# A change to a kernel

A Trainium2 kernel in Tile for eight cores. Each change is traced through the code before it is run; then its result is given, and at the end why.

## The inputs

From the reference program:

~~~python
kernel_name = 'mk_prb_d1_jaxref_r2_cb913a'
_drawn_inputs = setup_float32
def setup_float32(seed: int=0):
    np.random.seed(seed)
    _w = jnp.asarray
    def _L0_attn_setup():
        import jax, jax.numpy as jnp
        import numpy as np
        D_EMB = 512
        D_ATTN = 512
        NUM_HEADS = 16
        HEAD_DIM = D_ATTN // NUM_HEADS
        SEQ = 1024
        BS = 2
        key = jax.random.key(0)
        ks = jax.random.split(key, 6)
        s = 1.0 / np.sqrt(D_EMB)
        return {'x': jax.random.normal(ks[0], (BS, SEQ, D_EMB), dtype=jnp.float32), 'W_q': jax.random.uniform(ks[1], (D_ATTN, D_EMB), jnp.float32, -s, s), 'W_k': jax.random.uniform(ks[2], (D_ATTN, D_EMB), jnp.float32, -s, s), 'W_v': jax.random.uniform(ks[3], (D_ATTN, D_EMB), jnp.float32, -s, s), 'W_o': jax.random.uniform(ks[4], (D_ATTN, D_ATTN), jnp.float32, -s, s), 'b_o': jax.random.uniform(ks[5], (D_ATTN,), jnp.float32, -s, s)}
    _L0_attn_in = _L0_attn_setup()
    def _L0_ffn_setup():
        import jax, jax.numpy as jnp
        import numpy as np
        DIM = 512
        def _reference_tuple_inner(x, W_r, W_k, W_v, mu_r, mu_k):
            B, T, C = x.shape
            x_prev = jnp.concatenate([jnp.zeros((B, 1, C), x.dtype), x[:, :-1, :]], axis=1)
            xr = mu_r * x + (1.0 - mu_r) * x_prev
            xk = mu_k * x + (1.0 - mu_k) * x_prev
            r = jax.nn.sigmoid(jnp.einsum('btc,dc->btd', xr, W_r))
            k = jnp.einsum('btc,dc->btd', xk, W_k)
            k_act = jnp.square(jax.nn.relu(k))
            out = r * jnp.einsum('btc,dc->btd', k_act, W_v)
            new_state = x[:, -1, :]
            return (out, new_state)
        key = jax.random.key(0)
        ks = jax.random.split(key, 6)
        B, T, C = (8, 1024, DIM)
        x = jax.random.normal(ks[0], (B, T, C), dtype=jnp.float32)
        s = 1.0 / np.sqrt(C)
        W_r = jax.random.uniform(ks[1], (C, C), jnp.float32, -s, s)
        W_k = jax.random.uniform(ks[2], (C, C), jnp.float32, -s, s)
        W_v = jax.random.uniform(ks[3], (C, C), jnp.float32, -s, s)
        mu_r = jax.random.uniform(ks[4], (C,), jnp.float32)
        mu_k = jax.random.uniform(ks[5], (C,), jnp.float32)
        return {'x': x, 'W_r': W_r, 'W_k': W_k, 'W_v': W_v, 'mu_r': mu_r, 'mu_k': mu_k}
    _L0_ffn_in = _L0_ffn_setup()
    _d = {'L0_attn_x': _L0_attn_in['x'], 'L0_attn_W_q': _L0_attn_in['W_q'], 'L0_attn_W_k': _L0_attn_in['W_k'], 'L0_attn_W_v': _L0_attn_in['W_v'], 'L0_attn_W_o': _L0_attn_in['W_o'], 'L0_attn_b_o': _L0_attn_in['b_o'], 'L0_ffn_W_r': _L0_ffn_in['W_r'], 'L0_ffn_W_k': _L0_ffn_in['W_k'], 'L0_ffn_W_v': _L0_ffn_in['W_v'], 'L0_ffn_mu_r': _L0_ffn_in['mu_r'], 'L0_ffn_mu_k': _L0_ffn_in['mu_k']}
    _x0 = _d['L0_attn_x']
    _d['L0_attn_x'] = jax.random.normal(jax.random.fold_in(jax.random.key(0), 1), (4, 2048, 512), dtype=_x0.dtype)
    del _x0
    return _d
def setup_float32(seed=0):
    import zlib
    import numpy as np
    out = dict(_drawn_inputs(seed))
    spreads = {}
    factors = {'L0_attn_W_q': 6.755, 'L0_attn_W_k': 6.449, 'L0_ffn_W_r': 3.158, 'L0_ffn_mu_r': 6.455}
    for name, (base, spread) in spreads.items():
        noise = np.random.default_rng([zlib.crc32(name.encode()), seed]).standard_normal(out[name].shape)
        drawn = base * np.exp(spread * noise) if base else spread * noise
        out[name] = jnp.asarray(drawn.astype(out[name].dtype))
    for name, factor in factors.items():
        out[name] = (out[name] * factor).astype(out[name].dtype)
    return out
def setup_inputs():
    return {k: jnp.asarray(v).astype(jnp.bfloat16) for k, v in setup_float32(0).items()}
~~~

## The kernel

This version passes the check below. Parts that the changes do not touch are left out, as marked.

~~~python
import types
import numpy as np
import ml_dtypes
import concourse.bass as bass
from concourse import mybir
from concourse.libnrt import PhysicalAddress, get_dma_mask_from_physical, logical_to_physical_core_id
from concourse.kernels.custom_comms.operand import DstId, remote_transfer
BF = mybir.dt.bfloat16
F32 = mybir.dt.float32
I32 = mybir.dt.int32
OP = mybir.AluOpType
ACTF = mybir.ActivationFunctionType
SCALE = float(1.0 / np.sqrt(32.0))
SHIFT = 45.0
def input_shard_spec():
    return {}
def bits(mask):
    return [e for e in range(16) if mask >> e & 1]
def kernel(tc, ins, outs):
    nc = tc.nc
    x, out = ins["L0_attn_x"], outs[0]
    xf = x[:, :, :].rearrange("b t c -> (b t) c")
# ... lines 23 to 25 left out
    half = pid % 2
    ident_d = nc.inline_tensor(np.eye(128, dtype=ml_dtypes.bfloat16), name="ident_d")
    km = np.zeros((128, 2), np.float32)
    for p in range(128):
        km[p, (p // 32) % 2] = 1.0
    km_d = nc.inline_tensor(km, name="km_d")
    mm = np.zeros((128, 512), np.float32)
    for p in range(128):
        mm[p, 384 + p + 1:] = -1e9
    mm_d = nc.inline_tensor(mm, name="mm_d")
    tm = np.where(np.arange(128)[:, None] > np.arange(128)[None, :], -1e9, 0.0).astype(ml_dtypes.bfloat16)
    hm = np.zeros((128, 2, 2, 128), ml_dtypes.bfloat16)
    for r in range(128):
        for z in range(2):
# ... lines 40 to 44 left out
    with contextlib.ExitStack() as st:
        sb = st.enter_context(tc.sbuf_pool(name="sb", bufs=1))
        wk = st.enter_context(tc.sbuf_pool(name="wk", bufs=2))
        pp = st.enter_context(tc.sbuf_pool(name="pp", bufs=6))
        wn = st.enter_context(tc.sbuf_pool(name="wn", bufs=3))
        ps_s = st.enter_context(tc.psum_pool(name="ps_s", bufs=2))
        ps_a = st.enter_context(tc.psum_pool(name="ps_a", bufs=1))
        ps_m = st.enter_context(tc.psum_pool(name="ps_m", bufs=2))
        def T(shape, dt, name):
            return sb.tile(shape, dt, name=name)
        ET = mybir.EngineType
# ... lines 56 to 60 left out
        QT = T([128, 2, 2048], BF, "QT")
        KV2 = [T([128, 2, 2048], BF, "KA"), T([128, 2, 2048], BF, "KB")]
        V = T([128, 16, 8, 33], BF, "V")
        wcols = lambda n: 512 if n in "orkv" else 256
        WT = {n: T([128, 4, wcols(n)], BF, "wt" + n) for n in "QKVorkv"}
        mur = T([128, 2, 4], BF, "mu")
# ... lines 67 to 73 left out
        LO, HI = slice(0, 64), slice(64, 128)
        ROW = [LO, HI]
        xin = {c: wk.tile([128, 4, 512], BF, name=f"xin{c}", tag="xin") for c in (1, 0, 2, 3)}
        wnat = {}
        def wload(n, name, eng, own=None):
            if own is not None:
                w = wn.tile([128, 2, 512], BF, name="wn" + n, tag="wn")
                src = ins[name][bass.ds(own * 256, 256), :]
            else:
                w = wn.tile([128, 4, 512], BF, name="wn" + n, tag="wn")
                src = ins[name][:, :]
            eng.dma_start(out=w[:], in_=src.rearrange("(n p) c -> p n c", p=128))
            wnat[n] = w
        apid = nc.scalar.partition_id()
        ahalf = apid % 2
        xr4 = lambda c: xf[bass.ds(b0 + c * 512, 512), :].rearrange("(n p) c -> p n c", p=128)
        xoff = [0, 2, 4, 6, 7]
        nc.vector.memset(zer[:], 0.0)
# ... lines 92 to 105 left out
        def load_late():
            for c in (2, 3):
                nc.sync.dma_start(out=xin[c][:], in_=xr4(c))
            for i, name in enumerate(["L0_ffn_mu_r", "L0_ffn_mu_k"]):
                nc.sync.dma_start(out=mur[:, i, :], in_=ins[name][:].rearrange("(n p) -> p n", p=128))
            nc.sync.dma_start(out=bo[:], in_=ins["L0_attn_b_o"][:].unsqueeze(0).to_broadcast([128, 512]))
            for t, (q0, n) in zip(xoff, blocks):
                nc.sync.dma_start(out=xb[:, t:t + n // 256, :], in_=xf[bass.ds(b0 + half * (n // 2) + q0, n // 2), :].rearrange("(n p) c -> p n c", p=128))
        post = []
        def misc(shape, dt=F32):
            return ps_m.tile(shape, dt, name="misc", tag="misc")
        def evac(o, i, eng=None):
            if eng == "act":
                nc.scalar.copy(out=o, in_=i)
            elif eng == "post":
                post.append(lambda: nc.scalar.copy(out=o, in_=i))
            else:
                nc.vector.tensor_copy(o, i)
        def mm(z, o, lhsT, rhs, start, stop):
            nc.tensor.matmul(o, lhsT=lhsT, rhs=rhs, start=start, stop=stop, skip_group_check=True, tile_position=(64 * z, 0))
        def big(o, lhsT, rhs, start, stop):
            nc.tensor.matmul(o, lhsT=lhsT, rhs=rhs, start=start, stop=stop, skip_group_check=True)
        def wt_units(n, eng=None):
            cols = wcols(n)
            step = 1024 // cols
            def u(k0):
                m = misc([128, step, cols], BF)
                for kk in range(step):
                    for a in range(cols // 128):
                        nc.tensor.transpose(m[:, kk, a * 128:(a + 1) * 128], wnat[n][:, a, (k0 + kk) * 128:(k0 + kk + 1) * 128], ident[:])
                evac(WT[n][:, k0:k0 + step, :], m[:], eng)
            return [lambda k0=k0: u(k0) for k0 in range(0, 4, step)]
        def prep_units(c, eng=None):
            mv = wk.tile([128, 4, 2], F32, name="mv", tag="mv")
            rs = wk.tile([128, 4], F32, name="rs", tag="rs")
            xn = wk.tile([128, 4, 512], BF, name="xn", tag="xn")
            def stats(t):
                s6 = wk.tile([128, 6], F32, name="s6", tag="s6")
                nc.vector.bn_stats(s6[:], xin[c][:, t, :])
                nc.vector.bn_aggr(mv[:, t, :], s6[:])
            def rstd():
                v = wk.tile([128, 4], F32, name="v", tag="rv")
                y = wk.tile([128, 4], F32, name="y", tag="ry")
                a = wk.tile([128, 4], F32, name="a", tag="ra")
                nc.vector.tensor_scalar(v[:], mv[:, :, 1], 1e-5, None, OP.add)
                yi, vi = y[:].bitcast(I32), v[:].bitcast(I32)
                nc.vector.tensor_scalar(yi, vi, 1, None, OP.logical_shift_right)
                nc.vector.tensor_scalar(yi, yi, -1, 0x5F3759DF, OP.mult, OP.add)
                for it in range(2):
                    nc.vector.tensor_tensor(a[:], y[:], y[:], OP.mult)
                    nc.vector.scalar_tensor_tensor(a[:], a[:], -0.5, v[:], OP.mult, OP.mult)
                    o = rs if it == 1 else y
                    nc.vector.scalar_tensor_tensor(o[:], a[:], 1.5, y[:], OP.add, OP.mult)
            def norm(t):
                nc.vector.tensor_scalar(xn[:, t, :], xin[c][:, t, :], mv[:, t, 0:1], rs[:, t:t + 1], OP.subtract, OP.mult)
            def tr(t2, engs=(None, None)):
                m = misc([128, 4, 256], BF)
                for k in range(4):
                    for tt in range(2):
                        nc.tensor.transpose(m[:, k, tt * 128:(tt + 1) * 128], xn[:, 2 * t2 + tt, k * 128:(k + 1) * 128], ident[:])
                p0 = 2 + c * 512 + t2 * 256
                for h, e in enumerate(engs):
                    evac(xnT[:, 2 * h:2 * h + 2, p0:p0 + 256], m[:, 2 * h:2 * h + 2], e)
            def proj(n, g, eng=eng):
                m = misc([128, 512])
                p0 = 2 + c * 512
                for k in range(4):
                    big(m[:], WT[n][:, k, g * 128:(g + 1) * 128], xnT[:, k, p0:p0 + 512], k == 0, k == 3)
                sl = slice(c * 512, c * 512 + 512)
                if n == "Q":
                    evac(QT[:, g, sl], m[:], eng)
                else:
                    kt = wk.tile([128, 512], BF, name="kt", tag="kt")
                    evac(kt[:], m[:], "act" if eng == "act" else None)
                    for v in range(2):
                        nc.vector.tensor_scalar(KV2[v][:, g, sl], kt[:], kmask[:, v:v + 1], None, OP.mult)
            def vproj(t2, eng=eng):
                m = misc([128, 2, 8, 32])
                for tt in range(2):
                    p0 = 2 + c * 512 + (2 * t2 + tt) * 128
                    for k in range(4):
                        big(m[:, tt].rearrange("p h d -> p (h d)"), xnT[:, k, p0:p0 + 128], WT["V"][:, k, :], tt == 0 and k == 0, k == 3)
                evac(V[:, 4 * c + 2 * t2:4 * c + 2 * t2 + 2, :, 0:32], m[:], eng)
            return types.SimpleNamespace(stats=stats, rstd=rstd, norm=norm, tr=tr, proj=proj, v=vproj)
        def max_units():
            us = []
            cn = wn.tile([128, 4, 4, 128], BF, name="cn", tag="wn")
            cm = wk.tile([128, 4, 4, 2], F32, name="cm", tag="cm", bufs=1)
            us.append(lambda: nc.gpsimd.memset(cn[:], 0.0))
            for p in range(4):
                g, v = p // 2, p % 2
                for qts in ((0, 2), (1,), (3,)):
                    def u(p=p, g=g, v=v, qts=qts):
                        b = [misc([128, 512]) for _ in range(2)]
                        o = 0
                        for qt in qts:
                            nk = (qt + 1) * 128
                            for z in range(2):
                                mm(z, b[z][:, o:o + nk], QT[ROW[z], g, qt * 128:qt * 128 + 128], KV2[v][ROW[z], g, 0:nk], o == 0, True)
                            o += nk
                        for z in range(2):
                            o = 0
                            for qt in qts:
                                nk = (qt + 1) * 128
                                j = wk.tile([128, 512], BF, name="j", tag="junk", bufs=1)
                                nc.vector.tensor_tensor_reduce(j[:, 0:nk], b[z][:, o:o + nk], cmask[:, 512 - nk:512], 1.0, -3e38, OP.add, OP.max, accum_out=cm[:, p, qt, z:z + 1])
                                o += nk
                    us.append(u)
            def u2(p0):
                for p in (p0, p0 + 1):
                    nc.vector.tensor_scalar(cn[:, p, :, 0:65:64], cm[:, p, :, :], -1.0, None, OP.mult)
                m = misc([128, 2, 4, 128], BF)
                for p in range(2):
                    for qt in range(4):
                        nc.tensor.transpose(m[:, p, qt, :], cn[:, p0 + p, qt, :], ident[:])
                evac(crow[:, p0:p0 + 2, :], m[:].rearrange("q p t r -> q p (t r)"))
            us.append(lambda: u2(0))
            us.append(lambda: u2(2))
            return us
        F_t = {}
        def ffn_units(bi):
# ... lines 227 to 229 left out
            xo = wk.tile([128, 4, 260], BF, name="xo", tag="xo")
            d = wk.tile([128, 4, 256], BF, name="d", tag="d", bufs=1)
            xx = [wk.tile([128, 4, 256], BF, name=f"xx{i}", tag=f"xx{i}") for i in range(2)]
            ka = wk.tile([128, 4, 256], BF, name="ka", tag="ka")
            th = wk.tile([128, 2, 512], F32, name="th", tag="th", bufs=1)
            Ft = wk.tile([128, 2, 512], BF, name="Ft", tag="Ft", bufs=4)
            F_t[bi] = Ft
            def load():
                nc.sync.dma_start(out=xo[:, :, 0:no + 1], in_=xnT[:, :, bass.ds(half * no + (q0 + 1), no + 1)])
            def diff(k):
                nc.gpsimd.tensor_tensor(d[:, k, 0:no], xo[:, k, 0:no], xo[:, k, 1:no + 1], OP.subtract)
            def mix(i, k):
                nc.vector.tensor_scalar(xx[i][:, k, 0:no], d[:, k, 0:no], omu[:, i, k:k + 1], None, OP.mult)
                nc.gpsimd.tensor_tensor(xx[i][:, k, 0:no], xx[i][:, k, 0:no], xo[:, k, 1:no + 1], OP.add)
            def bias(t, h):
                sl = slice(256 * h, 256 * h + 256)
                nc.gpsimd.tensor_tensor(xb[:, xoff[bi] + t, sl], xb[:, xoff[bi] + t, sl], bo[:, sl], OP.add)
            def rproj(t):
                m = misc([128, 512])
                for k in range(4):
                    big(m[:], xx[0][:, k, t * 128:(t + 1) * 128], WT["r"][:, k, :], k == 0, k == 3)
                post.append(lambda: nc.scalar.activation(th[:, t, :], m[:], ACTF.Tanh, scale=0.5))
            def kproj(h):
# ... lines 253 to 258 left out
                kr = wk.tile([128, 4, 256], BF, name="kr", tag="kr")
# ... lines 260 to 269 left out
        def consts():
            nc.vector.tensor_scalar(omu[:], mur[:], -1.0, 1.0, OP.mult, OP.add)
        CT = [wk.tile([128, 2, 2, n // 2], BF, name=f"ct{i}", tag="ct") for i, (q0, n) in enumerate(blocks)]
        CX = [T([128, 2, 2, n // 2], BF, f"cx{i}") for i, (q0, n) in enumerate(blocks)]
        OO = [wk.tile([128, n // 256, 512], BF, name=f"oo{i}", tag="oo") for i, (q0, n) in enumerate(blocks)]
        OG = [nc.dram_tensor(f"og{i}", [128, 8, n // 256, 512], BF) if i < 3 else T([128, 8, n // 256, 512], BF, f"og{i}") for i, (q0, n) in enumerate(blocks)]
        with tc.collective(replica_groups=[list(range(8))], shared_outs=[t[:] for t in CX] + [t[:, :, :, :] for t in OG], sems=10) as cc:
            sx, sg = cc.sems[:5], cc.sems[5:]
            def exch(bi):
# ... lines 279 to 288 left out
                cc.wait_inc(sx[bi], 16, acquire=[CX[bi][:]], expected_ns=1500)
            def gather(bi):
                q0, n = blocks[bi]
                for arm in tc.SwitchCoreId([mybir.EngineType.Pool, mybir.EngineType.SP], n=512):
                    ps = arm.pa.phys
                    me = arm.logical % 8
                    pd = logical_to_physical_core_id(arm.logical - me, arm.node_id_4, trn_type="TRN2")
                    sel = bits(get_dma_mask_from_physical(ps, pd))[:8]
                    cc.remote_dma(OG[bi][:, me, :, :], OO[bi][:], remote_sem=sg[bi], pid=PhysicalAddress.from_phys(pd).pnc, routing_id=arm.pa.rid, dma_engine_mask=sum(1 << e for e in sel))
                    if me == 0:
                        cc.wait_inc(sg[bi], 64, acquire=[OG[bi][:, :, :, :]])
                        ov = of.rearrange("(b r) c -> b r c", b=4)[:, q0:q0 + n, :].rearrange("b (h t p) c -> p b h t c", h=2, p=128)
                        for b in range(4):
                            nc.sync.dma_start(out=ov[:, b], in_=OG[bi][:, 2 * b:2 * b + 2, :, :])
            ctxs = {}
            def ctr(bi):
                q0, n = blocks[bi]
                nq, no = n // 128, n // 2
                ctx = ctxs[bi]
                m = misc([128, 2, 2, no], BF)
                for e in range(nq):
                    for g in range(2):
                        hf, off = divmod(e * 128, no)
                        nc.tensor.transpose(m[:, hf, g, off:off + 128], ctx[:, e, g * 128:(g + 1) * 128], ident[:])
                evac(CT[bi][:], m[:])
                exch(bi)
            def oproj(bi, t):
                m = misc([128, 512])
                for k in range(4):
                    big(m[:], CX[bi][:, k // 2, k % 2, t * 128:(t + 1) * 128], WT["o"][:, k, :], k == 0, k == 3)
                nc.vector.tensor_tensor(OO[bi][:, t, :], m[:], F_t[bi][:, t, :], OP.add)
            ck = dict(pe=0.0, act=0.0, dve=0.0, pool=0.0)
            banks = [0.0, 0.0]
            end = {}
            units = []
            LAT = 130.0
            def add(name, fn, deps=(), pe=1052.0, mode=128, chain=(), nb=1, pre=0.0):
                units.append(types.SimpleNamespace(name=name, fn=fn, deps=list(deps), pe=pe, mode=mode, chain=list(chain), nb=nb, pre=pre))
            def ready(u):
                return max([0.0] + [end[d] + l for d, l in u.deps]) if all(d in end for d, l in u.deps) else 1e18
            def issue(u):
                t0 = ck["pe"]
                u.fn()
                units.remove(u)
                t = ready(u)
                if u.pre:
                    t = ck["dve"] = max(ck["dve"], t) + u.pre
                    t += LAT
                if u.pe:
                    for _ in range(u.nb):
                        t = max(t, banks.pop(0))
                    t = max(ck["pe"], t) + u.pe + (217.0 if u.mode == 128 else 0.0)
                    ck["pe"] = t
                free = None
                for e, d in u.chain:
                    t = ck[e] = max(ck[e], t + LAT) + d
                    free = free or t + LAT
                if u.pe:
                    banks.extend([free] * u.nb)
                end[u.name] = t + LAT
                return ck["pe"] - t0
            def pick(only=None):
                for u in [u for u in units if not u.pe]:
                    e = u.chain[0][0] if u.chain else None
                    if only is not None and u.name not in only:
                        continue
                    if e is None:
                        if ready(u) <= ck["pe"]:
                            issue(u)
                    elif ck[e] <= ck["pe"] + 300.0 and ready(u) <= max(ck["pe"], ck[e]):
                        issue(u)
                for u in units:
                    if only is not None and u.name not in only:
                        continue
                    if u.pe and ready(u) <= ck["pe"] + 100.0 and max(banks[:u.nb]) <= ck["pe"] + 300.0 and (not u.pre or ck["dve"] <= ck["pe"]):
                        return u
                return None
            def force(names):
                any(n not in end for n in names) and print('DBGF', round(ck['pe']/1000,1), [n for n in names if n not in end])
                only = set(names)
                for u in reversed(units):
                    if u.name in only:
                        only.update(d for d, l in u.deps)
                while any(n not in end for n in names):
                    u = pick(only)
                    if u:
                        issue(u)
                    else:
                        ck["pe"] += 100.0
                    flush()
            def flush():
                while post:
                    post.pop(0)()
            def make_steps(bi):
                q0, n = blocks[bi]
                nkt = (q0 + n) // 128
                order = list(range(q0 // 128, nkt)) + list(range(q0 // 128))
                w = 512 // n
                order = [tuple(order[a:a + w]) for a in range(0, len(order), w)]
                return [(bi, p, i, i == order[0], i == order[-1]) for p in range(4) for i in order]
            S, acc, Pt, tS, tP = {}, {}, {}, {}, {}
            sfree, accf = [0.0, 0.0], [0.0]
            def geo(st):
                q0, n = blocks[st[0]]
                tiles = []
                for j, kt in enumerate(st[2]):
                    lo = max(0, kt * 128 - q0)
                    tiles.append((kt, lo, j * n - (lo if j else 0), kt * 128 >= q0))
                return q0, n, tiles, tiles[0][1], tiles[-1][2] + n
            def cost(cols):
                return max(25.0, cols / 1.95)
            def sstep(st):
                bi, p, ks, first, last = st
                q0, n, tiles, lo0, hi0 = geo(st)
                exact = q0 == 0
                g, v = p // 2, p % 2
                m = ps_s.tile([128, 2, 512], F32, name="S", tag="S")
                S[st] = m
                t = max(ck["pe"], sfree.pop(0))
                for a, (i, lo, cb, dia) in enumerate(tiles):
                    for z in range(2):
                        mm(z, m[:, z, cb + lo:cb + n], KV2[v][ROW[z], g, i * 128:(i + 1) * 128], QT[ROW[z], g, q0 + lo:q0 + n], a == 0, not exact)
                    t += cost(n - lo)
                    if exact:
                        if dia:
                            for k in range(2):
                                w = 64 + 64 * k
                                for z in range(2):
                                    mm(z, m[:, z, lo:lo + w], hmask[ROW[z], 0, k, :], hmask[ROW[z], 1, k, 0:w], False, False)
                                t += cost(w)
                        for z in range(2):
                            mm(z, m[:, z, lo:n], ones[ROW[z], :], crow[ROW[z], p, q0 + lo:q0 + n], False, True)
                        t += cost(n - lo)
                ck["pe"] = t
                tS[st] = t + LAT
            def expstep(st):
                bi, p, ks, first, last = st
                q0, n, tiles, lo0, hi0 = geo(st)
                exact = q0 == 0
                P = pp.tile([128, 2, 512], BF, name="P", tag="P")
                Pt[st] = P
                nc.scalar.activation(P[:, :, lo0:hi0], S.pop(st)[:, :, lo0:hi0], ACTF.Exp, bias=(0.0 if exact else -SHIFT), scale=SCALE)
                if not exact:
                    for i, lo, cb, dia in tiles:
                        if dia:
                            d = P[:, :, cb + lo:cb + lo + 128]
                            nc.gpsimd.affine_select(d, d, [[0, 2], [1, 128]], OP.is_ge, 0.0, base=0, channel_multiplier=-1)
                ex = 2 * (hi0 - lo0) / 1.2 + 51.0
                ck["act"] = max(ck["act"], tS.pop(st)) + ex
                sfree.append(ck["act"] + LAT)
                tP[st] = ck["act"] + LAT
                if not exact:
                    for _ in [d for d in tiles if d[3]]:
                        ck["pool"] = max(ck["pool"], tP[st]) + 350.0
                        tP[st] = ck["pool"] + LAT
                return ex
            def pvstep(st):
                bi, p, ks, first, last = st
                q0, n, tiles, lo0, hi0 = geo(st)
                nq = n // 128
                g, v = p // 2, p % 2
                P = Pt.pop(st)
                if bi not in ctxs:
                    ctxs[bi] = wk.tile([128, 4, 256], BF, name="ctx", tag="ctx")
                ctx = ctxs[bi]
                if first:
                    acc[p] = [ps_a.tile([128, 4, 2, 33], F32, name=f"acc{z}", tag=f"acc{z}") for z in range(2)]
                t = max(ck["pe"], tP.pop(st), accf[0] if first else 0.0)
                for a, (i, lo, cb, dia) in enumerate(tiles):
                    for e in range(lo // 128, nq):
                        t += 50.0
                        for hh in range(2):
                            for z in range(2):
                                mm(z, acc[p][z][:, e, hh, :], P[ROW[z], hh, cb + e * 128:cb + (e + 1) * 128], V[ROW[z], i, 4 * g + v + 2 * hh, :], first and a == 0 and e == lo // 128 and hh == 0, last)
                if last:
                    t1 = wk.tile([128, 4, 2, 33], F32, name="t1", tag="t1")
                    t2 = wk.tile([128, 4, 2, 33], F32, name="t2", tag="t2")
                    rl = wk.tile([128, 4, 2], F32, name="rl", tag="rl")
                    nc.vector.tensor_copy(t1[:, 0:nq], acc[p][1][:, 0:nq])
                    nc.vector.tensor_tensor(t2[:, 0:nq], acc[p][0][:, 0:nq], t1[:, 0:nq], OP.add)
                    nc.vector.tensor_copy(lall[:, bi, p, 0:nq, :], t2[:, 0:nq, :, 32])
                    nc.vector.reciprocal(rl[:, 0:nq], lall[:, bi, p, 0:nq, :])
                    for hh in range(2):
                        h = 4 * g + v + 2 * hh
                        nc.vector.tensor_tensor(ctx[:, 0:nq, h * 32:h * 32 + 32], t2[:, 0:nq, hh, 0:32], rl[:, 0:nq, hh:hh + 1].to_broadcast([128, nq, 32]), OP.mult)
                    d = max(ck["dve"], t + LAT)
                    accf[0] = d + 250.0 * nq / 2 + LAT * 2
                    ck["dve"] = d + 700.0 + 190.0 * nq
                    if p == 3:
                        end[f"ctx{bi}"] = ck["dve"] + LAT
                ck["pe"] = t
            def spin(n):
                b = misc([128, 512])
                for _ in range(n):
                    big(b[:, 0:256], zer[:, 0:128], zer[:, 0:256], True, True)
            with tc.manual_schedule(engines={ET.PE, ET.Activation, ET.DVE}):
                spin(18)
                p1 = prep_units(1, "act")
                p0 = prep_units(0, 'post')
                for t in range(4):
                    p1.stats(t)
                for n in "QK":
                    for u in wt_units(n, "act"):
                        u()
                p1.rstd()
                spin(12)
                for t2 in range(2):
                    p1.norm(2 * t2)
                    p1.norm(2 * t2 + 1)
                    p1.tr(t2, (None, "act"))
                p0.stats(0)
                p1.proj("Q", 0)
# ... lines 501 to 503 left out
                p0.stats(3)
                for u in wt_units("V", "act"):
                    u()
                p0.rstd()
                for t in range(4):
                    p0.norm(t)
            with tc.manual_schedule(engines={ET.PE, ET.Activation, ET.DVE, ET.Pool}):
                load_late()
                p1.v(0)
                p1.v(1)
                end["n01"] = 0.0
                end["n03"] = 500.0
                end["tr11"] = 0.0
                def add_ln(c, pu, dep=()):
                    for t in range(4):
                        add(f"s{c}{t}", lambda t=t: pu.stats(t), dep, pe=0.0, chain=[("dve", 750.0)])
                    add(f"rs{c}", pu.rstd, [(f"s{c}3", 0)], pe=0.0, chain=[("dve", 1700.0)])
                    for t in range(4):
                        add(f"n{c}{t}", lambda t=t: pu.norm(t), [(f"rs{c}", 0)], pe=0.0, chain=[("dve", 323.0)])
                def add_tr(c, pu):
                    for t2 in range(2):
                        add(f"tr{c}{t2}", lambda t2=t2: pu.tr(t2), [(f"n{c}{2 * t2 + 1}", 0)], pe=856.0, chain=[("dve", 670.0)])
                def add_p(c, pu, what):
                    for w in what.split():
                        fn = (lambda w=w: pu.v(int(w[1]))) if w[0] == "V" else (lambda w=w: pu.proj(w[0], int(w[1])))
                        add(f"{w}{c}", fn, [(f"tr{c}1", 0)], chain=[("dve", 598.0), ("dve", 526.0)] if w[0] == "K" else [("act", 478.0)])
                def add_w(n, name, dep):
                    add(f"L{n}", lambda: wload(n, name, nc.sync), dep, pe=0.0)
                    for k, u in enumerate(wt_units(n)):
                        add(f"w{n}{k}", u, [(f"L{n}", 4000)], pe=856.0, chain=[("dve", 598.0)])
                prevf = [None]
                def add_fl(bi, dep=[]):
                    f = ffn_units(bi)
                    q0 = blocks[bi][0]
                    c = q0 // 512
                    old = [(f"fr{prevf[0]}0", 0), (f"fk{prevf[0]}0", 0)] if prevf[0] is not None else []
                    prevf[0] = bi
                    add(f"fl{bi}", f.load, [(f"tr{c}1", 2000)] + ([(f"tr{c - 1}1", 2000)] if c and q0 % 512 == 0 else []) + old + dep, pe=0.0)
                    for k in range(4):
                        add(f"fd{bi}{k}", lambda k=k: f.diff(k), [(f"fl{bi}", 3000)], pe=0.0, chain=[("pool", 623.0)])
                    for i in range(2):
                        for k in range(4):
                            add(f"f{'mn'[i]}{bi}{k}", lambda i=i, k=k: f.mix(i, k), [(f"fd{bi}{k}", 0), ("consts", 0)], pe=0.0, chain=[("dve", 196.0), ("pool", 623.0)])
                    for t in range(f.nt):
                        for h in range(2):
                            add(f"fb{bi}{t}{h}", lambda t=t, h=h: f.bias(t, h), [(f"fn{bi}3", 0)], pe=0.0, chain=[("pool", 623.0)])
                    return f
                def add_f(bi, f):
                    for t in range(f.nt):
                        add(f"fr{bi}{t}", lambda t=t: f.r(t), [(f"fm{bi}3", 0), ("wr1", 0)], chain=[("act", 478.0)])
                    for h in range(f.nk):
                        add(f"fk{bi}{h}", lambda h=h: f.k(h), [(f"fn{bi}3", 0), ("wk1", 0)], chain=[("dve", 602.0), ("dve", 335.0)])
                    for t in range(f.nt):
                        add(f"fv{bi}{t}", lambda t=t: f.v(t), [(f"fk{bi}{f.nk - 1}", 0), (f"fr{bi}{t}", 0), (f"fb{bi}{t}1", 0), ("wv1", 0)], chain=[("dve", 602.0), ("pool", 1246.0)])
                def add_ctr(bi):
                    add(f"ctr{bi}", lambda: ctr(bi), [(f"ctx{bi}", 0)], pe=856.0 * blocks[bi][1] / 512, chain=[("dve", 598.0)])
                def add_o(bi):
                    nt = blocks[bi][1] // 256
                    for t in range(nt):
                        add(f"o{bi}{t}", lambda t=t: oproj(bi, t), [(f"ctr{bi}", 5500), (f"fv{bi}{t}", 0), ("wo1", 0)], chain=[("dve", 602.0)])
                    add(f"g{bi}", lambda: gather(bi), [(f"o{bi}{nt - 1}", 0)], pe=0.0)
                mx = max_units()
                def add_mx(k, dep):
                    add(f"mx{k}", mx[k], [(dep, 0)], pe=[263.0, 131.0, 263.0][(k - 1) % 3], mode=64, chain=[("dve", [1340.0, 670.0, 1204.0][(k - 1) % 3])], nb=2)
                add_tr(0, p0)
                add_p(0, p0, "K0 V0 V1")
                p2 = prep_units(2, "post")
                add_ln(2, p2)
                add("mx0", mx[0], pe=0.0, chain=[("pool", 1000.0)])
                add("Q1b", lambda: p1.proj("Q", 1, "post"), chain=[("act", 478.0)])
                add("K1b", lambda: p1.proj("K", 1, "post"), chain=[("dve", 598.0), ("dve", 526.0)])
                add_p(0, p0, "K1")
                add_tr(2, p2)
                add_p(2, p2, "K0 Q0 V0 V1 K1 Q1")
                add("consts", consts, [("V12", 0)], pe=0.0, chain=[("dve", 80.0)])
                add_w("r", "L0_ffn_W_r", [("V10", 4000)])
                add_w("k", "L0_ffn_W_k", [("V10", 6000)])
                f0 = add_fl(0, [("V12", 0)])
                add_ctr(0)
                add_p(0, p0, "Q0")
                add_w("v", "L0_ffn_W_v", [("wr1", 0)])
                for k in range(1, 7):
                    add_mx(k, "Q00")
                    if k == 2:
                        add_p(0, p0, "Q1")
                p3 = prep_units(3)
                add_ln(3, p3, [("Q10", 0)])
                add("mx13", mx[13], [("mx6", 0)], pe=856.0, chain=[("dve", 598.0)], pre=250.0)
                add_w("o", "L0_attn_W_o", [("wk1", 0)])
                add_f(0, f0)
                for k in range(7, 13):
                    add_mx(k, "Q10")
                add_o(0)
                add("mx14", mx[14], [("mx12", 0)], pe=856.0, chain=[("dve", 598.0)], pre=250.0)
                add_tr(3, p3)
                f1 = add_fl(1)
                add_ctr(1)
# ... lines 601 to 613 left out
                add_f(4, f4)
                need = {1: ["Q02", "K02", "V12"], 2: ["mx13", "ctr0"], 3: ["K03", "Q03", "V13", "ctr1"], 4: ["ctr2"]}
                allst = [s for b in range(5) for s in make_steps(b)]
                EVERY = [900.0, 900.0, 1500.0, 1400.0, 1400.0]
                def before(st):
                    bi, p, i, first, last = st
                    if bi == 0 and i[0] < 4:
                        force(["K00"])
                    elif p == 2 and first:
                        force({0: ["Q1b", "K1b", "K10"], 1: ["K12", "Q12"], 2: ["mx14"], 3: ["K13", "Q13"], 4: []}[bi])
                    elif p == 0 and first and bi:
                        force(need[bi])
                pend = []
                hold = [0]
                def pv_one():
                    st = pend.pop(0)
                    if st[0] == 0 and st[2][0] < 4:
                        force(["V10"])
                    pvstep(st)
                sstep(allst[0])
                since = 0.0
                for k, st in enumerate(allst):
                    if k + 1 < len(allst):
                        before(allst[k + 1])
                    since += expstep(st)
                    if st[3]: print('DBG', st, {k:round(v/1000,1) for k,v in ck.items()}, [u.name for u in units][:8])
                    flush()
                    pend.append(st)
                    for _ in range(2):
                        if pend and (len(pend) >= 5 or max(tP[pend[0]], accf[0] if pend[0][3] else 0.0) <= ck["pe"] + 50.0):
                            pv_one()
                    if k + 1 < len(allst):
                        sstep(allst[k + 1])
                    if len(pend) >= 3 and max(tP[pend[0]], accf[0] if pend[0][3] else 0.0) <= ck["pe"] + 50.0:
                        pv_one()
                    while True:
                        u = pick()
                        if not u or (since < EVERY[st[0]] and ck["act"] - ck["pe"] < 0.6 * u.pe):
                            break
                        if since >= EVERY[st[0]]:
                            since = 0.0
                        issue(u)
                while pend:
                    pv_one()
                force([u.name for u in units])
                ctr(4)
                oproj(4, 0)
                gather(4)
~~~

## The check

Each version is built for the chip and then run in the instruction-level simulator with its race detector on. The run must end, and the outputs must be finite and agree with the reference within bounds. A version can fail by a data race, a semaphore race, a deadlock, NaN or inf, wrong values, a read of memory that it has not written, or a refusal by the build. The simulator fills memory that was never written with NaN and refuses most reads of bytes that still belong to an earlier tile. Tile gives a tile its slot at its first write; tiles of one tag take their slots in the order in which the code first writes them, while other ready work may be reordered; a deadlock over slots is found when the kernel is built. The race detector takes semaphore waits and drains, with what follows from them, as order. Queue order serves between TensorE's matmuls and transposes, except in the row-tile case below; on another engine it does not order a compute instruction's write after an earlier compute instruction's read, whatever the distance. It also counts as data races, when nothing orders them, two engines on one PSUM bank and 32-partition quadrant, reads included; two matmuls from different row tiles of one tiling mode into one bank and quadrant; and two Pool instructions in which different Q7 cores both read or both write the same 16 partitions, the cores being counted from each operand's start partition. A wait on an engine's compute instruction covers its earlier compute instructions. Most reads of SBUF or PSUM bytes last written under another tensor's name are refused, padding included.

## Change 1, to the kernel above

~~~diff
--- before.py
+++ after.py
@@ -47,9 +47,8 @@
         wk = st.enter_context(tc.sbuf_pool(name="wk", bufs=2))
         pp = st.enter_context(tc.sbuf_pool(name="pp", bufs=6))
         wn = st.enter_context(tc.sbuf_pool(name="wn", bufs=3))
-        ps_s = st.enter_context(tc.psum_pool(name="ps_s", bufs=2))
+        ps_s = st.enter_context(tc.psum_pool(name="ps_s", bufs=3))
         ps_a = st.enter_context(tc.psum_pool(name="ps_a", bufs=1))
-        ps_m = st.enter_context(tc.psum_pool(name="ps_m", bufs=2))
         def T(shape, dt, name):
             return sb.tile(shape, dt, name=name)
         ET = mybir.EngineType
@@ -112,8 +111,27 @@
             for t, (q0, n) in zip(xoff, blocks):
                 nc.sync.dma_start(out=xb[:, t:t + n // 256, :], in_=xf[bass.ds(b0 + half * (n // 2) + q0, n // 2), :].rearrange("(n p) c -> p n c", p=128))
         post = []
+        pair, paired = [None, 0], [False]
+        ring, ptr, cur, wait = [0.0] * 3, [0], [0], [0.0]
+        def slot(name):
+            cur[0] = ptr[0] % 3
+            wait[0] = ring[cur[0]]
+            ptr[0] += 1
+            return ps_s.tile([128, 2, 512], F32, name=name, tag="S")
         def misc(shape, dt=F32):
-            return ps_m.tile(shape, dt, name="misc", tag="misc")
+            if pair[0] is None or pair[1] == 2:
+                pair[:] = [slot("misc"), 0]
+            v = pair[0][:, pair[1], :]
+            pair[1] += 1
+            if not paired[0]:
+                pair[0] = None
+            if dt == BF:
+                v = v.bitcast(BF)
+            v = v[:, 0:int(np.prod(shape[1:]))]
+            names = "abc"[:len(shape) - 1]
+            if len(names) == 1:
+                return v
+            return v.rearrange(f"p ({' '.join(names)}) -> p {' '.join(names)}", **dict(zip(names, shape[1:])))
         def evac(o, i, eng=None):
             if eng == "act":
                 nc.scalar.copy(out=o, in_=i)
@@ -318,7 +336,6 @@
                     big(m[:], CX[bi][:, k // 2, k % 2, t * 128:(t + 1) * 128], WT["o"][:, k, :], k == 0, k == 3)
                 nc.vector.tensor_tensor(OO[bi][:, t, :], m[:], F_t[bi][:, t, :], OP.add)
             ck = dict(pe=0.0, act=0.0, dve=0.0, pool=0.0)
-            banks = [0.0, 0.0]
             end = {}
             units = []
             LAT = 130.0
@@ -328,6 +345,10 @@
                 return max([0.0] + [end[d] + l for d, l in u.deps]) if all(d in end for d, l in u.deps) else 1e18
             def issue(u):
                 t0 = ck["pe"]
+                if u.nb == 2:
+                    pair[0] = None
+                first = pair[0] is None or pair[1] == 2
+                wait[0] = 0.0
                 u.fn()
                 units.remove(u)
                 t = ready(u)
@@ -335,16 +356,14 @@
                     t = ck["dve"] = max(ck["dve"], t) + u.pre
                     t += LAT
                 if u.pe:
-                    for _ in range(u.nb):
-                        t = max(t, banks.pop(0))
-                    t = max(ck["pe"], t) + u.pe + (217.0 if u.mode == 128 else 0.0)
+                    t = max(ck["pe"], t, wait[0]) + u.pe + (217.0 if u.mode == 128 and first else 0.0)
                     ck["pe"] = t
                 free = None
                 for e, d in u.chain:
                     t = ck[e] = max(ck[e], t + LAT) + d
                     free = free or t + LAT
                 if u.pe:
-                    banks.extend([free] * u.nb)
+                    ring[cur[0]] = max(0.0 if first else ring[cur[0]], free)
                 end[u.name] = t + LAT
                 return ck["pe"] - t0
             def pick(only=None):
@@ -360,7 +379,7 @@
                 for u in units:
                     if only is not None and u.name not in only:
                         continue
-                    if u.pe and ready(u) <= ck["pe"] + 100.0 and max(banks[:u.nb]) <= ck["pe"] + 300.0 and (not u.pre or ck["dve"] <= ck["pe"]):
+                    if u.pe and ready(u) <= ck["pe"] + 100.0 and (ring[ptr[0] % 3] <= ck["pe"] + 300.0 or not u.pe) and (not u.pre or ck["dve"] <= ck["pe"]):
                         return u
                 return None
             def force(names):
@@ -387,7 +406,7 @@
                 order = [tuple(order[a:a + w]) for a in range(0, len(order), w)]
                 return [(bi, p, i, i == order[0], i == order[-1]) for p in range(4) for i in order]
             S, acc, Pt, tS, tP = {}, {}, {}, {}, {}
-            sfree, accf = [0.0, 0.0], [0.0]
+            sslot, accf = {}, [0.0]
             def geo(st):
                 q0, n = blocks[st[0]]
                 tiles = []
@@ -402,9 +421,11 @@
                 q0, n, tiles, lo0, hi0 = geo(st)
                 exact = q0 == 0
                 g, v = p // 2, p % 2
-                m = ps_s.tile([128, 2, 512], F32, name="S", tag="S")
+                pair[0] = None
+                m = slot("S")
+                sslot[st] = cur[0]
                 S[st] = m
-                t = max(ck["pe"], sfree.pop(0))
+                t = max(ck["pe"], wait[0])
                 for a, (i, lo, cb, dia) in enumerate(tiles):
                     for z in range(2):
                         mm(z, m[:, z, cb + lo:cb + n], KV2[v][ROW[z], g, i * 128:(i + 1) * 128], QT[ROW[z], g, q0 + lo:q0 + n], a == 0, not exact)
@@ -435,7 +456,7 @@
                             nc.gpsimd.affine_select(d, d, [[0, 2], [1, 128]], OP.is_ge, 0.0, base=0, channel_multiplier=-1)
                 ex = 2 * (hi0 - lo0) / 1.2 + 51.0
                 ck["act"] = max(ck["act"], tS.pop(st)) + ex
-                sfree.append(ck["act"] + LAT)
+                ring[sslot.pop(st)] = ck["act"] + LAT
                 tP[st] = ck["act"] + LAT
                 if not exact:
                     for _ in [d for d in tiles if d[3]]:
@@ -614,7 +635,7 @@
                 add_f(4, f4)
                 need = {1: ["Q02", "K02", "V12"], 2: ["mx13", "ctr0"], 3: ["K03", "Q03", "V13", "ctr1"], 4: ["ctr2"]}
                 allst = [s for b in range(5) for s in make_steps(b)]
-                EVERY = [900.0, 900.0, 1500.0, 1400.0, 1400.0]
+                EVERY = [1100.0, 1700.0, 1900.0, 1900.0, 1900.0]
                 def before(st):
                     bi, p, i, first, last = st
                     if bi == 0 and i[0] < 4:
@@ -630,29 +651,40 @@
                     if st[0] == 0 and st[2][0] < 4:
                         force(["V10"])
                     pvstep(st)
-                sstep(allst[0])
+                paired[0] = True
+                for st in allst[:2]:
+                    before(st)
+                    sstep(st)
                 since = 0.0
+                def pv_ready():
+                    return pend and max(tP[pend[0]], accf[0] if pend[0][3] else 0.0) <= ck["pe"] + 50.0
                 for k, st in enumerate(allst):
-                    if k + 1 < len(allst):
-                        before(allst[k + 1])
                     since += expstep(st)
                     if st[3]: print('DBG', st, {k:round(v/1000,1) for k,v in ck.items()}, [u.name for u in units][:8])
                     flush()
                     pend.append(st)
                     for _ in range(2):
-                        if pend and (len(pend) >= 5 or max(tP[pend[0]], accf[0] if pend[0][3] else 0.0) <= ck["pe"] + 50.0):
+                        if len(pend) >= 5 or pv_ready():
                             pv_one()
-                    if k + 1 < len(allst):
-                        sstep(allst[k + 1])
-                    if len(pend) >= 3 and max(tP[pend[0]], accf[0] if pend[0][3] else 0.0) <= ck["pe"] + 50.0:
-                        pv_one()
                     while True:
                         u = pick()
-                        if not u or (since < EVERY[st[0]] and ck["act"] - ck["pe"] < 0.6 * u.pe):
+                        if not u or (since < 2 * EVERY[st[0]] and ring[ptr[0] % 3] - ck["pe"] < 0.8 * u.pe):
                             break
-                        if since >= EVERY[st[0]]:
-                            since = 0.0
                         issue(u)
+                        since -= EVERY[st[0]] * u.pe / 1052.0
+                        u = pick()
+                        if pair[0] is not None and pair[1] == 1 and u and u.nb == 1:
+                            issue(u)
+                            since -= EVERY[st[0]] * u.pe / 1052.0
+                        pair[0] = None
+                        flush()
+                        if pv_ready():
+                            pv_one()
+                    if k + 2 < len(allst):
+                        before(allst[k + 2])
+                        sstep(allst[k + 2])
+                    if len(pend) >= 3 and pv_ready():
+                        pv_one()
                 while pend:
                     pv_one()
                 force([u.name for u in units])
~~~

### Trace

1. The diff, hunk by hunk.
 - Pools: `ps_s` goes from 2 to 3 bufs and `ps_m` goes away. An S tile is `[128, 2, 512]` F32, two banks.
 - `misc`: returns one bank of a tag "S" tile, reshaped or bitcast. With `paired[0]` true, two calls share a tile. `slot` counts `ptr` over a model `ring` of three.
 - `banks` is removed. `issue` resets `pair` for `nb == 2` and waits on `ring`.
 - `pick`: the test on `banks` becomes `ring[ptr[0] % 3] <= ck["pe"] + 300.0`.
 - `sfree` becomes `sslot` and `ring`, in `sstep` and `expstep`.
 - `EVERY` grows to 1100 to 1900.
 - Main loop: two `sstep` calls run ahead, and units are issued in pairs under a new break test, before `before(allst[k + 2])`.

2. PSUM space. Three S slots of two banks make 6. `acc0` and `acc1` are 4·2·33·4 = 1056 bytes each, padded to one bank, so 2 more. The total is 8 of 8 banks, and it fits.

3. Views from `misc`. `pair[0][:, v, :]` is 512 F32, 2 KiB, one bank. For BF the bitcast gives 1024 elements. `[128, 4, 256]`, `[128, 2, 4, 128]` and `[128, step, cols]` with `step = 1024 // cols` each use 1024; `[128, 2, 8, 32]` in F32 uses 512. The names "abc" do not collide with "p". All operands remain inside one bank.

4. Does pairing put two engines on one bank? Unit A fills bank 0 and is evacuated while unit B fills bank 1. The banks differ. For `nb == 2` (the `mx` units) `pair[0] = None` comes first, so `b[0]` with row tile 0 takes bank 0 and `b[1]` with row tile 64 takes bank 1. The Trainium skill makes a collision a matter of bank and quadrant, and different row tiles stay in different banks here. `start` also clears only the bank it writes, so a neighbour's group survives.

5. Can slots deadlock? At the first write of S(k+2), S(k+1) still awaits its exp. A misc pair has its `post` copies flushed in code before that: `flush()` follows the issue in the loop and in `force`. So at most one earlier S tile has accessors later in code, and a third slot comes back from an evacuation already traced. P tiles: `pend` holds at most 4 after the pops, against 6 bufs. With slots handed out as they come free, there is no cycle.

6. What order of units does the new loop produce? `fn()` is traced when `issue` runs, so the model clock decides code order, and code order decides which data a reader gets. The `blocks` line is left out, but `xoff` gives sizes 512, 512, 512, 256, 256. The first block must start at 512: `before` tests `i[0] < 4` for block 0, p1 is prepared first, and the exact block (`q0 == 0`) needs `mx13` at `need[2]`. So the order for block 0 is 4, 5, 6, 7, 0, 1, 2, 3, with one key tile per step.

7. Start of the loop, by hand. All clocks and `ring` are 0.
 - `before(allst[0])` and `before(allst[1])` force nothing (tiles 4 and 5, p = 0, bi = 0).
 - `sstep(0)`: 512/1.95 = 262.6, pe = 262.6, tS = 392.6.
 - `sstep(1)`: lo = 128, 384/1.95 = 196.9, pe = 459.5, tS = 589.5.

8. Trip k = 0. exp costs 1024/1.2 + 51 = 904.3, so act = 1296.9 and the slot of S(0) is free at 1426.9. `since` = 904.3. tP becomes 1906.9 after the Pool mask, so no PV runs. `pick` issues `s20` and returns `tr00` (ready 0, third ring entry 0). The break test: `since < 2 * EVERY[0]` is 904.3 < 2200, and `ring - pe` = 0 − 459.5 is below 0.8·856 = 684.8. Both hold, so the loop breaks and `tr00` is not issued. `sstep(2)`: 131.3, pe = 590.8. In the earlier version `since` 904.3 was not below 900, so `tr00` was issued here.

9. Trip k = 1. act = 1987.9, the slot of S(1) is free at 2117.9, `since` = 1595.3. `pick` issues `s21`. The next ring entry is S(0)'s, 1426.9, and 1426.9 <= 890.8 is false, so every PE unit is refused and `pick` returns None. `sstep(3)` waits to 1426.9 and adds 65.6: pe = 1492.5.

10. Trip k = 2. exp adds 477.7, `since` = 2073. PV of step 0 needs 1906.9 <= 1542.5, false, and `pend` is 3. `pick` issues `s22`; the next entry is 2117.9 against 1792.5, so again no PE unit. Then `before(allst[4])`, whose tile is 0, calls `force(["K00"])`. No transpose unit of chunk 0 has been issued.

11. What does that `force` issue? `only` starts as {K00}. Going back through `units`, K00 adds its one dependency, `[(f"tr{c}1", 0)]`, which is tr01, and tr01 adds n03. `tr00` is nobody's dependency. `pick(only)` skips every name outside `only`, so tr01 and then K00 are traced while tr00 is still in `units`.

12. Effect. `proj("K", 0)` for c = 0 reads `xnT[:, k, p0:p0 + 512]`, columns 2 to 513. tr01 writes columns 258 to 513; columns 2 to 257 belong to tr00, which comes later. Tile orders a later write after this read and not the reverse. Nothing printed writes these columns before; p1 wrote chunk 1, from 514 on. Lines 67 to 73 and 92 to 105 are left out, and a memset of all of `xnT` there would turn NaN into wrong values. Otherwise the matmul reads NaN-filled SBUF, and `KV2[v][:, 0, 0:256]` becomes NaN; the mask multiply by 0 keeps NaN. `sstep(4)` and exp carry it into P and the accumulators.

13. Does a second place fail likewise? `force(["V10"])` pulls in tr01 but not V00, while PV of tiles 0 and 1 reads the V tiles that V00 writes. Whether V00 is issued by then depends on later trips; the same weakness, not needed for the verdict.

14. Weighing. The PSUM total, views, banks and slots hold. The fault is certain from the model clock: the stricter issue rule leaves `tr00` unissued when K00 is forced, and the dependency list does not name it. K00 reads never-written columns of `xnT`, first showing as NaN in the K projection of chunk 0. A report as an unwritten read, or wrong values after an unseen memset, is less likely. The forecast is failure by NaN.

Verdict before the run: it produces NaN or inf (chance of passing: 5 in 100).

### Result

The version read memory that it had not written, or went out of bounds.

~~~text
concourse.bass_interp.WorkerFailure: Worker process crashed during simulation: 1 (exit code 1), 2 (exit code 1), 3 (exit code 1), 4 (exit code 1), 5 (exit code 1), 6 (exit code 1), 7 (exit code 1), 8 (exit code 1)
Worker 1 raised RuntimeError: Attempt to read data for sbuf tensor xnT_118 (id: 10) accessed memory that's partially uninitialized
(The other workers' errors are in this exception's `raised`, and on stderr.)
~~~

## Trying a fix

Steps 11 and 12 found this fault: xnT_118 is the `xnT` whose columns 2 to 257 `tr00` had not yet written when K00 was forced. Step 13's V00 gap, and like gaps in the s, n and mx units, need order-only dependencies, which `force` follows.

~~~diff
--- before.py
+++ after.py
@@ -538,15 +538,15 @@
                 def add_ln(c, pu, dep=()):
                     for t in range(4):
-                        add(f"s{c}{t}", lambda t=t: pu.stats(t), dep, pe=0.0, chain=[("dve", 750.0)])
+                        add(f"s{c}{t}", lambda t=t: pu.stats(t), list(dep) + ([(f"s{c}{t - 1}", -1e9)] if t else []), pe=0.0, chain=[("dve", 750.0)])
                     add(f"rs{c}", pu.rstd, [(f"s{c}3", 0)], pe=0.0, chain=[("dve", 1700.0)])
                     for t in range(4):
-                        add(f"n{c}{t}", lambda t=t: pu.norm(t), [(f"rs{c}", 0)], pe=0.0, chain=[("dve", 323.0)])
+                        add(f"n{c}{t}", lambda t=t: pu.norm(t), [(f"rs{c}", 0)] + ([(f"n{c}{t - 1}", -1e9)] if t else []), pe=0.0, chain=[("dve", 323.0)])
                 def add_tr(c, pu):
                     for t2 in range(2):
-                        add(f"tr{c}{t2}", lambda t2=t2: pu.tr(t2), [(f"n{c}{2 * t2 + 1}", 0)], pe=856.0, chain=[("dve", 670.0)])
+                        add(f"tr{c}{t2}", lambda t2=t2: pu.tr(t2), [(f"n{c}{2 * t2 + 1}", 0)] + ([(f"tr{c}0", -1e9)] if t2 else []), pe=856.0, chain=[("dve", 670.0)])
                 def add_p(c, pu, what):
                     for w in what.split():
                         fn = (lambda w=w: pu.v(int(w[1]))) if w[0] == "V" else (lambda w=w: pu.proj(w[0], int(w[1])))
-                        add(f"{w}{c}", fn, [(f"tr{c}1", 0)], chain=[("dve", 598.0), ("dve", 526.0)] if w[0] == "K" else [("act", 478.0)])
+                        add(f"{w}{c}", fn, [(f"tr{c}1", 0)] + ([(f"V0{c}", -1e9)] if w == "V1" else []), chain=[("dve", 598.0), ("dve", 526.0)] if w[0] == "K" else [("act", 478.0)])
                 def add_w(n, name, dep):
                     add(f"L{n}", lambda: wload(n, name, nc.sync), dep, pe=0.0)
@@ -586,5 +586,5 @@
                 mx = max_units()
                 def add_mx(k, dep):
-                    add(f"mx{k}", mx[k], [(dep, 0)], pe=[263.0, 131.0, 263.0][(k - 1) % 3], mode=64, chain=[("dve", [1340.0, 670.0, 1204.0][(k - 1) % 3])], nb=2)
+                    add(f"mx{k}", mx[k], [(dep, 0), (f"mx{k - 1}", -1e9)], pe=[263.0, 131.0, 263.0][(k - 1) % 3], mode=64, chain=[("dve", [1340.0, 670.0, 1204.0][(k - 1) % 3])], nb=2)
                 add_tr(0, p0)
                 add_p(0, p0, "K0 V0 V1")
~~~

`force` now collects tr00 with tr01, V00 with V10, and all earlier s, n and mx siblings, so each is traced before its reader. The lag of -1e9 adds order without moving a ready time. Every added name on the printed lines is added earlier in `units`, so the closure finds it; chunk 3's V0 is likely listed before V1 on a left-out line. A slot or collision fault further on, hidden until now, is the main risk. Chance of passing: 76 in 100.

The patched version passed the check.

The run confirms that the order-only dependencies remove the unwritten read of `xnT`; the patched version was not run on a chip. They cure the fault and keep the change's slots and pairing. The s, n, V and mx hunks were not tested alone. Chaining mx7 behind mx6 is more order than their data needs. The projections that name only `wr1`, `wk1`, `wv1` or `wo1` merit the same link. So do the `fr` units, which read what all four `fm` units of their block write but name only `fm{bi}3`, and the gather units, which name only the last `o` unit of their block. V0 before V1 for chunk 3 was a guess at left-out lines.

## Why change 1 failed

The rule comes from Tile and the kernel's `force`: traced order decides which data a reader gets, and a forced unit brings only the units that its dependencies name. Before the change the list was as short, but the old break test, with its lower `EVERY`, let `tr00` be issued at k = 0. A chip would be harmed (not run): its matmul would multiply whatever bytes those columns held.

The trace in hindsight. The cause was right, but the kind of report was not: the run refused the read. Steps 8 to 11 decided it, and they hold.

Step 12 is false in "Otherwise the matmul reads NaN-filled SBUF": the simulator raised on the partially uninitialized `xnT`, so no NaN travelled on. Step 14 is false in "A report as an unwritten read, or wrong values after an unseen memset, is less likely": the first of these was the report. Its "first showing as NaN in the K projection of chunk 0" is false for the same reason.

The result settles the doubt over left-out lines: no unseen memset covered all of `xnT`. Step 6 inferred `blocks`.

Step 13's weakness is closed in the patched version, where V1 names V0 of its chunk.

To carry over. When a change moves the thresholds of a model-clock scheduler, check that each unit's dependencies, followed back, reach every writer of what it reads that may still be unissued, because a forced unit pulls in only what is named.
